# Two-layer compressed interaction network, summed over embeddings, pipelined by batch tile

A Trainium2 kernel in raw Bass, and a series of changes to it. Each change is traced through the code, then its result is given.

The kernel handles 32 tiles of 16 batch rows, with 512 columns per tile, and each compute engine runs `step` as a software pipeline in which layer 1 of the next tile comes before layer 2 of the current one. The sync engine fills three slots of `R`, `V` and `far`; the vector engine multiplies fields into the five-slot ring `z`, GPSIMD makes the `far` products in `zs` and part of layer 2 in `zp`, and the tensor engine contracts these with the weights into `acc1` and `acc2`. The scalar engine copies `V` and `Hd` into PSUM as `Vp` and `Hp`, applies bias and Relu, and sends the hidden half through two DMAs into `Hd`. Each tile has four layer 1 groups and six layer 2 groups of `z`, counted by `z_made` and `z_used`, and a product may write its ring slot once the group five earlier has been used. Order across engines comes from explicit semaphore waits, most with counts computed from the tile number.

## The reference

~~~python
import numpy as np
import jax
import jax.numpy as jnp
def _softmax(x, axis=-1):
    return jax.nn.softmax(x, axis=axis)
def _gelu(x):
    return jax.nn.gelu(x, approximate=True)
def _silu(x):
    return jax.nn.silu(x)
def _sigmoid(x):
    return jax.nn.sigmoid(x)
def _layernorm(x, axis=-1, eps=1e-05):
    m = jnp.mean(x, axis=axis, keepdims=True)
    v = jnp.var(x, axis=axis, keepdims=True)
    return (x - m) / jnp.sqrt(v + eps)
def _scatter_add(tgt, idx, src, axis=0):
    return tgt.at[idx].add(src)
def _segment_sum(src, seg, n):
    return jax.ops.segment_sum(src, seg, n)
kernel_name = 'mk_rec_standalone_d1_rec_r8_c379e7'
def setup_inputs(seed: int=0):
    np.random.seed(seed)
    _w = jnp.asarray
    def _rec_inputs():
        import jax
        import jax.numpy as jnp
        _rk = jax.random.key(seed)
        r_x = -0.000292821 + 1.00034 * jax.random.normal(jax.random.fold_in(_rk, 1), (512, 64, 32), jnp.float32)
        return r_x
    r_x = _rec_inputs()
    def _L0_rec_setup():
        import jax, jax.numpy as jnp
        import numpy as np
        B, F, E = (256, 64, 32)
        H1, H2 = (64, 64)
        def _cin_layer(x0, hidden, W, b, n_fields, h_prev):
            Wr = W.reshape(W.shape[0], n_fields, h_prev)
            z = jnp.einsum('ofh,bef,beh->boe', Wr, x0, hidden) + b[:, None]
            return jax.nn.relu(z)
        key = jax.random.key(seed)
        k_x, k_w1, k_b1, k_w2, k_b2 = jax.random.split(key, 5)
        x = jax.random.normal(k_x, (B, F, E), dtype=jnp.float32)
        lim1 = float(np.sqrt(6.0 / (F * F + 2 * H1)))
        W1 = jax.random.uniform(k_w1, (2 * H1, F * F), jnp.float32, -lim1, lim1)
        b1 = jnp.zeros((2 * H1,), jnp.float32)
        lim2 = float(np.sqrt(6.0 / (F * H1 + H2)))
        W2 = jax.random.uniform(k_w2, (H2, F * H1), jnp.float32, -lim2, lim2)
        b2 = jnp.zeros((H2,), jnp.float32)
        return {'x': x, 'W1': W1, 'b1': b1, 'W2': W2, 'b2': b2}
    _L0_rec_all = _L0_rec_setup()
    _L0_rec_in = {k: v for k, v in _L0_rec_all.items() if k in ('W1', 'b1', 'W2', 'b2')}
    del _L0_rec_all
    return {'r_x': r_x, 'L0_rec_W1': _L0_rec_in['W1'], 'L0_rec_b1': _L0_rec_in['b1'], 'L0_rec_W2': _L0_rec_in['W2'], 'L0_rec_b2': _L0_rec_in['b2']}
def reference(r_x, L0_rec_W1, L0_rec_b1, L0_rec_W2, L0_rec_b2):
    import jax
    import jax.numpy as jnp
    def _L0_rec_ref(x, W1, b1, W2, b2):
        import jax, jax.numpy as jnp
        import numpy as np
        B, F, E = (256, 64, 32)
        H1, H2 = (64, 64)
        def _cin_layer(x0, hidden, W, b, n_fields, h_prev):
            Wr = W.reshape(W.shape[0], n_fields, h_prev)
            z = jnp.einsum('ofh,bef,beh->boe', Wr, x0, hidden) + b[:, None]
            return jax.nn.relu(z)
        x0 = jnp.transpose(x, (0, 2, 1))
        z1 = _cin_layer(x0, x0, W1, b1, F, F)
        direct1, nxt = (z1[:, :H1, :], z1[:, H1:, :])
        hidden1 = jnp.transpose(nxt, (0, 2, 1))
        z2 = _cin_layer(x0, hidden1, W2, b2, F, H1)
        out = jnp.concatenate([direct1, z2], axis=1)
        return jnp.sum(out, axis=-1)
    y = _L0_rec_ref(r_x, L0_rec_W1, L0_rec_b1, L0_rec_W2, L0_rec_b2)
    return y
_drawn_inputs = setup_inputs
def setup_inputs(seed=0):
    import zlib
    import numpy as np
    out = dict(_drawn_inputs(seed))
    spreads = {'L0_rec_b1': (0.0, 0.1), 'L0_rec_b2': (0.0, 0.1)}
    factors = {}
    for name, (base, spread) in spreads.items():
        noise = np.random.default_rng([zlib.crc32(name.encode()), seed]).standard_normal(out[name].shape)
        drawn = base * np.exp(spread * noise) if base else spread * noise
        out[name] = jnp.asarray(drawn.astype(out[name].dtype))
    for name, factor in factors.items():
        out[name] = (out[name] * factor).astype(out[name].dtype)
    return out
~~~

## The kernel

This version passes the check below.

~~~python
import concourse.bass as bass
from concourse import mybir
from contextlib import ExitStack
F = 64
O1, O2 = 128, 64
E = 32
W = 512
BT = W // E
NT = 8
NC1, NC2 = 2, 4
G = 4
NA = NC1 * NT // G
HG = NT // G
NB = (NC2 - 1) * HG
NP = HG
RING = 5
SLOTS = 3
LEAD = NA
STEP = NA + NB
AFTER_B = 4
def build(nc, turned, dup, w1, w1_swapped, w2, partner, b1, b2, out_direct, out_second):
    f32 = mybir.dt.float32
    ALU = mybir.AluOpType
    ACT = mybir.ActivationFunctionType
    AX = mybir.AxisListType
    tiles = turned.shape[0]
    LOOPS = (tiles - 2) // SLOTS
    assert 1 + SLOTS * LOOPS == tiles - 1 and STEP % RING == 0
    ctx = ExitStack()
    with ctx:
        def sb(name, shape):
            return ctx.enter_context(nc.sbuf_tensor(name, shape, f32))
        def pb(name, shape):
            return ctx.enter_context(nc.psum_tensor(name, shape, f32))
        def sem(name):
            return ctx.enter_context(nc.semaphore(name))
        R = sb("R", [128, SLOTS, NT, W])
        V = sb("V", [128, SLOTS, NC1, W])
        far = sb("far", [32, SLOTS, 2, W])
        w1_sb = sb("w1_sb", [128, NC1 * NT + 1, O1])
        w1_sw = sb("w1_sw", [128, NC1 * NT + 1, O1])
        w2_sb = sb("w2_sb", [128, NC2 * NT, O2])
        partner_sb = sb("partner_sb", [128, 1])
        b1_sb = sb("b1_sb", [O1, 1])
        b2_sb = sb("b2_sb", [2 * O2, 1])
        z = sb("z", [128, RING, G, W])
        zp = sb("zp", [128, NP, G, W])
        zs = sb("zs", [32, SLOTS, W])
        hid = sb("hid", [128, W])
        Hd = sb("Hd", [128, SLOTS, W])
        direct = sb("direct", [64, W])
        second = sb("second", [128, W // 2])
        sum_direct = sb("sum_direct", [64, tiles, BT])
        sum_second = sb("sum_second", [128, tiles, BT // 2])
        Vp = pb("Vp", [128, NC1, W])
        Hp = pb("Hp", [128, NC2 - 1, W])
        acc1 = pb("acc1", [O1, W])
        acc2 = pb("acc2", [2 * O2, W])
        w1_loaded = sem("w1_loaded")
        w2_loaded = sem("w2_loaded")
        w1_ready = sem("w1_ready")
        r_loaded = [sem(f"r_loaded{s}") for s in range(SLOTS)]
        v_loaded = [sem(f"v_loaded{s}") for s in range(SLOTS)]
        v_ready = sem("v_ready")
        h_ready = sem("h_ready")
        hid_ready = sem("hid_ready")
        hd_loaded = sem("hd_loaded")
        direct_ready = sem("direct_ready")
        second_ready = sem("second_ready")
        direct_summed = sem("direct_summed")
        second_summed = sem("second_summed")
        z_made = sem("z_made")
        z_used = sem("z_used")
        zp_made = sem("zp_made")
        zp_used = sem("zp_used")
        zs_made = sem("zs_made")
        stored = sem("stored")
        block = ctx.enter_context(nc.Block())
        def tile(n, k):
            return SLOTS * n + k
        def times(n, k, count, more=0):
            return n * (SLOTS * count) + (k * count + more)
        def is_first(n, k):
            return isinstance(n, int) and (n, k) == (0, 0)
        def rounds(n, k):
            return n + k // SLOTS + 1
        def ahead(n, k):
            return 0 if isinstance(n, int) and tile(n, k) == tiles - 1 else NA
        def a_group(n, k, a):
            return times(n, k - 1, STEP, LEAD + a)
        def b_group(n, k, b):
            return times(n, k, STEP, LEAD + ahead(n, k) + b)
        def steps(engine, step):
            step(0, 0)
            with engine.Fori(0, LOOPS) as n:
                for k in range(1, 1 + SLOTS):
                    step(n, k)
        @block.sync
        def _(sp):
            def addresses(n, k):
                at = (times(n, k, 160 * W), times(n, k, 160 * W, 32 * W), times(n, k, 156 * W))
                return at if isinstance(n, int) else tuple(sp.snap(v) for v in at)
            def load(n, k, at):
                s = k % SLOTS
                sp.dma_start(V[:, s, :, :],
                             bass.AP(tensor=dup.tensor, offset=at[0],
                                     ap=[[W, 128], [32 * W, NC1], [1, W]])).then_inc(v_loaded[s], 16)
                sp.dma_start(far[:, s, :, :],
                             bass.AP(tensor=dup.tensor, offset=at[1],
                                     ap=[[2 * W, 32], [64 * W, 2], [1, W]])).then_inc(v_loaded[s], 16)
                sp.dma_start(R[:, s, :, :],
                             bass.AP(tensor=turned.tensor, offset=at[2],
                                     ap=[[W, 128], [4 * W, NT], [1, W]])).then_inc(r_loaded[s], 16)
            def reload(n, k):
                at = addresses(n, k)
                sp.wait_ge(z_used, b_group(n, k - SLOTS, NB))
                load(n, k, at)
            sp.dma_start(w1_sb[:], w1).then_inc(w1_loaded, 16)
            sp.dma_start(w1_sw[:], w1_swapped).then_inc(w1_loaded, 16)
            sp.dma_start(b1_sb[:], b1).then_inc(w1_loaded, 16)
            sp.dma_start(partner_sb[:], partner).then_inc(w1_loaded, 16)
            load(0, 0, addresses(0, 0))
            load(0, 1, addresses(0, 1))
            sp.dma_start(w2_sb[:], w2).then_inc(w2_loaded, 16)
            sp.dma_start(b2_sb[:], b2).then_inc(w2_loaded, 16)
            load(0, 2, addresses(0, 2))
            loads = (tiles - SLOTS) // SLOTS
            with sp.Fori(1, 1 + loads) as n:
                for k in range(SLOTS):
                    reload(n, k)
            for k in range((tiles - SLOTS) % SLOTS):
                reload(1 + loads, k)
            sp.wait_ge(direct_summed, tiles)
            sp.dma_start(out_direct, sum_direct[:]).then_inc(stored, 16)
            sp.wait_ge(second_summed, tiles)
            sp.dma_start(out_second, sum_second[:]).then_inc(stored, 16)
            sp.wait_ge(stored, 32)
        @block.scalar
        def _(act):
            def copy_v(n, k):
                act.wait_ge(v_loaded[k % SLOTS], 32 * rounds(n, k))
                nc.scalar.activation(Vp[:], V[:, k % SLOTS, :, :], ACT.Copy).then_inc(v_ready, 1)
            def turn_h(n, k):
                act.wait_ge(hd_loaded, times(n, k + 1, 32))
                s = k % SLOTS
                for c in range(1, NC2):
                    size = 64 if c == 2 else 32
                    for q in range(0, 128, size):
                        to = (q + 32 * c) % 128
                        last = nc.scalar.activation(Hp[to:to + size, c - 1, :], Hd[q:q + size, s, :], ACT.Copy)
                last.then_inc(h_ready, 1)
            def take_z1(n, k, done):
                act.wait_ge(z_used, done)
                j = tile(n, k)
                act.wait_ge(hd_loaded, times(n, k, 32))
                nc.scalar.activation(hid[64:128, :], acc1[64:128, :], ACT.Relu,
                                     bias=b1_sb[64:128, :]).then_inc(hid_ready, 1)
                act.wait_ge(direct_summed, j)
                nc.scalar.activation(direct[:], acc1[0:64, :], ACT.Relu,
                                     bias=b1_sb[0:64, :]).then_inc(direct_ready, 1)
                act.wait_ge(hid_ready, j + 1)
                for r in range(2):
                    act.dma_start(Hd[r::2, k % SLOTS, :], hid[64:128, :]).then_inc(hd_loaded, 16)
            def take_z2(n, k):
                act.wait_ge(z_used, b_group(n, k, NB))
                nc.scalar.activation(second[:], acc2[:, 0:W // 2], ACT.Relu,
                                     bias=b2_sb[:]).then_inc(second_ready, 1)
            def step(n, k):
                act.wait_ge(z_made, LEAD if is_first(n, k) else a_group(n, k, NA))
                copy_v(n, k + 1)
                if not is_first(n, k):
                    act.wait_ge(z_made, b_group(n, k - 1, NB))
                turn_h(n, k)
                if not is_first(n, k):
                    take_z2(n, k - 1)
                take_z1(n, k + 1, a_group(n, k + 1, NA))
            act.wait_ge(w1_loaded, 64)
            copy_v(0, 0)
            take_z1(0, 0, LEAD)
            act.wait_ge(w2_loaded, 32)
            steps(act, step)
            n, k = LOOPS, 1
            act.wait_ge(z_made, b_group(n, k - 1, NB))
            turn_h(n, k)
            take_z2(n, k - 1)
            act.wait_ge(second_summed, tile(n, k))
            take_z2(n, k)
        @block.vector
        def _(dve):
            def products(group, ring, other, n, k, c, half):
                if not isinstance(group, int) or group >= RING:
                    dve.wait_ge(z_used, group - RING + 1)
                s = k % SLOTS
                nc.vector.tensor_tensor(
                    z[:, ring % RING, :, :], other.unsqueeze(1).to_broadcast([128, G, W]),
                    R[:, s, half * G:(half + 1) * G, :], ALU.mult).then_inc(z_made, 1)
            def layer1(n, k, first, ring):
                dve.wait_ge(r_loaded[k % SLOTS], 16 * rounds(n, k))
                dve.wait_ge(v_ready, tile(n, k) + 1)
                for a in range(NA):
                    products(first + a, ring + a, Vp[:, NC1 - 1 - a // HG, :], n, k, a // HG, a % HG)
            def sum_z1(n, k):
                j = tile(n, k)
                dve.wait_ge(direct_ready, j + 1)
                nc.vector.tensor_reduce(sum_direct[:, bass.ds(j, 1), :].rearrange("p o b -> p (o b)"),
                                        direct[:].rearrange("p (b e) -> p b e", e=E),
                                        AX.X, ALU.add).then_inc(direct_summed, 1)
            def sum_z2(n, k):
                j = tile(n, k)
                dve.wait_ge(second_ready, j + 1)
                nc.vector.tensor_reduce(sum_second[:, bass.ds(j, 1), :].rearrange("p o b -> p (o b)"),
                                        second[:].rearrange("p (b e) -> p b e", e=E),
                                        AX.X, ALU.add).then_inc(second_summed, 1)
            def layer2(n, k):
                dve.wait_ge(h_ready, tile(n, k) + 1)
                for b in range(NB):
                    if b == AFTER_B:
                        sum_z1(n, k)
                        if not is_first(n, k):
                            sum_z2(n, k - 1)
                    products(b_group(n, k, b), LEAD + ahead(n, k) + b, Hp[:, b // HG, :], n, k, 1 + b // HG, b % HG)
            def step(n, k):
                layer1(n, k + 1, a_group(n, k + 1, 0), LEAD)
                layer2(n, k)
            dve.wait_ge(w1_loaded, 64)
            nc.vector.tensor_tensor(w1_sb[:, 1:, :], w1_sb[:, 1:, :], w1_sw[:, 1:, :], ALU.add).then_inc(w1_ready, 1)
            nc.vector.scalar_tensor_tensor(out=w1_sb[:, 0, :], in0=w1_sw[:, 0, :], scalar=partner_sb[:, 0:1],
                                           in1=w1_sb[:, 0, :], op0=ALU.mult, op1=ALU.add).then_inc(w1_ready, 1)
            layer1(0, 0, 0, 0)
            steps(dve, step)
            n, k = LOOPS, 1
            layer2(n, k)
            sum_z2(n, k)
        @block.gpsimd
        def _(pool):
            def far_products(n, k):
                pool.wait_ge(v_loaded[k % SLOTS], 32 * rounds(n, k))
                s = k % SLOTS
                nc.gpsimd.tensor_tensor(zs[:, s, :], far[:, s, 0, :], far[:, s, 1, :],
                                        ALU.mult).then_inc(zs_made, 1)
            def layer2(n, k):
                s = k % SLOTS
                pool.wait_ge(r_loaded[s], 16 * rounds(n, k))
                pool.wait_ge(hd_loaded, times(n, k + 1, 32))
                for g in range(NP):
                    if not is_first(n, k):
                        pool.wait_ge(zp_used, times(n, k - 1, NP, g + 1))
                    nc.gpsimd.tensor_tensor(
                        zp[:, g, :, :], Hd[:, s, :].unsqueeze(1).to_broadcast([128, G, W]),
                        R[:, s, g * G:(g + 1) * G, :], ALU.mult).then_inc(zp_made, 1)
            def step(n, k):
                far_products(n, k + 1)
                layer2(n, k)
            far_products(0, 0)
            steps(pool, step)
            layer2(LOOPS, 1)
        @block.tensor
        def _(pe):
            def layer1(n, k, first, ring):
                j = tile(n, k)
                pe.wait_ge(zs_made, j + 1)
                if not is_first(n, k):
                    pe.wait_ge(direct_ready, j)
                nc.tensor.matmul(acc1[:], w1_sb[0:32, NC1 * NT, :], zs[:, k % SLOTS, :],
                                 start=True, stop=False)
                for a in range(NA):
                    pe.wait_ge(z_made, first + a + 1)
                    for g in range(G):
                        last = nc.tensor.matmul(acc1[:], w1_sb[:, a * G + g, :], z[:, (ring + a) % RING, g, :],
                                                start=False, stop=(a == NA - 1 and g == G - 1))
                    last.then_inc(z_used, 1)
            def contract2(kt, products, first, final):
                for half in range(2):
                    last = nc.tensor.matmul(acc2[half * O2:(half + 1) * O2, 0:W // 2], w2_sb[:, kt, :],
                                            products[:, half * (W // 2):(half + 1) * (W // 2)],
                                            start=first, stop=final)
                return last
            def layer2(n, k):
                if not is_first(n, k):
                    pe.wait_ge(second_ready, tile(n, k))
                for b in range(NB):
                    pe.wait_ge(z_made, b_group(n, k, b + 1))
                    for g in range(G):
                        last = contract2(NT + b * G + g, z[:, (LEAD + ahead(n, k) + b) % RING, g, :],
                                         b == 0 and g == 0, b == NB - 1 and g == G - 1)
                    last.then_inc(z_used, 1)
                    if b in (2, 4):
                        p = (b - 2) // 2
                        pe.wait_ge(zp_made, times(n, k, NP, p + 1))
                        for g in range(G):
                            last = contract2(p * G + g, zp[:, p, g, :], False, False)
                        last.then_inc(zp_used, 1)
            def step(n, k):
                layer1(n, k + 1, a_group(n, k + 1, 0), LEAD)
                layer2(n, k)
            pe.wait_ge(w1_ready, 2)
            layer1(0, 0, 0, 0)
            pe.wait_ge(w2_loaded, 32)
            steps(pe, step)
            layer2(LOOPS, 1)
def kernel(r_x, L0_rec_W1, L0_rec_b1, L0_rec_W2, L0_rec_b2):
    import numpy as np
    import concourse.bacc as bacc
    from concourse import mybir
    from concourse.bass_utils import run_bass_kernel_spmd as run
    x = np.asarray(r_x)
    tiles = x.shape[0] // BT
    xt = x.reshape(tiles, BT, F, E).transpose(0, 2, 1, 3).reshape(tiles, F, W)
    row = np.arange(128 + 4 * (NT - 1))
    turned = np.ascontiguousarray(xt[:, (row // 2 + row % 2) % F, :])
    dup = np.ascontiguousarray(xt[:, ((np.arange(160) - 32) // 2) % F, :])
    i, r = np.arange(128) // 2, np.arange(128) % 2
    t = np.arange(NT)
    f = (i[:, None] + 2 * t[None, :] + r[:, None]) % F
    h = (i[:, None] - 16 * np.arange(NC2)[None, :]) % F
    ff = np.broadcast_to(f[:, None, :], (128, NC2, NT)).reshape(128, NC2 * NT)
    hh = np.broadcast_to(h[:, :, None], (128, NC2, NT)).reshape(128, NC2 * NT)
    w2 = np.asarray(L0_rec_W2).reshape(O2, F, F)
    w2 = np.ascontiguousarray(w2[:, ff, hh].transpose(1, 2, 0))
    near = np.arange(128) % 32
    f1 = np.concatenate([ff[:, :NC1 * NT], near[:, None]], axis=1)
    h1 = np.concatenate([hh[:, :NC1 * NT], near[:, None] + 32], axis=1)
    w1 = np.asarray(L0_rec_W1).reshape(O1, F, F)
    w1a = np.ascontiguousarray(w1[:, f1, h1].transpose(1, 2, 0))
    w1b = np.ascontiguousarray(w1[:, h1, f1].transpose(1, 2, 0))
    arrays = {
        "turned": turned, "dup": dup, "w1": w1a, "w1_swapped": w1b, "w2": w2,
        "partner": (np.arange(128) % 2).astype(np.float32).reshape(128, 1),
        "b1": np.asarray(L0_rec_b1).reshape(O1, 1).copy(),
        "b2": np.tile(np.asarray(L0_rec_b2).reshape(O2, 1), (2, 1)),
    }
    nc = bacc.Bacc("TRN2", target_bir_lowering=False, num_devices=1)
    f32 = mybir.dt.float32
    args = [nc.dram_tensor(name, a.shape, f32, kind="ExternalInput").ap() for name, a in arrays.items()]
    out_direct = nc.dram_tensor("out_direct", (O2, tiles, BT), f32, kind="ExternalOutput").ap()
    out_second = nc.dram_tensor("out_second", (2 * O2, tiles, BT // 2), f32, kind="ExternalOutput").ap()
    build(nc, *args, out_direct, out_second)
    result = run(nc, [arrays], core_ids=[0]).results[0]
    direct = result["out_direct"].reshape(O2, tiles * BT)
    second = result["out_second"].reshape(2, O2, tiles, BT // 2).transpose(1, 2, 0, 3).reshape(O2, tiles * BT)
    return np.ascontiguousarray(np.concatenate([direct, second], axis=0).T)
~~~

## The check

Each version is built for the chip and then run in the instruction-level simulator with its race detector on. The run must end, and the outputs must be finite and agree with the reference within bounds. A version can fail by a data race (a PSUM bank conflict among them), a semaphore race, a deadlock, NaN or inf, wrong values, a read of memory that it has not written, or a refusal by the build. The simulator fills memory that was never written with NaN and refuses most reads of bytes that still belong to an earlier tile.

## Change 1, to the kernel above

~~~diff
--- before.py
+++ after.py
@@ -112,8 +112,12 @@
                              bass.AP(tensor=turned.tensor, offset=at[2],
                                      ap=[[W, 128], [4 * W, NT], [1, W]])).then_inc(r_loaded[s], 16)
             def reload(n, k):
+                made, made_pool = b_group(n, k - SLOTS, NB), times(n, k - SLOTS + 1, NP)
+                if not isinstance(n, int):
+                    made, made_pool = sp.snap(made), sp.snap(made_pool)
                 at = addresses(n, k)
-                sp.wait_ge(z_used, b_group(n, k - SLOTS, NB))
+                sp.wait_ge(z_made, made)
+                sp.wait_ge(zp_made, made_pool)
                 load(n, k, at)
             sp.dma_start(w1_sb[:], w1).then_inc(w1_loaded, 16)
             sp.dma_start(w1_sw[:], w1_swapped).then_inc(w1_loaded, 16)
~~~

`reload` now waits on `z_made` and `zp_made`, with counts snapped inside the loop, where it waited on `z_used`. Two things are to be checked: whether these counts cover every read of the slot's `R`, `V` and `far` by the vector, scalar and GPSIMD engines, and whether each rewrite of `zs` and `Hd` still follows the last read of the tile `SLOTS` earlier.

For tile j, `made` is 10(j − 3) + 14 and `made_pool` is 2(j − 2). The vector engine's last read of tile j − 3 in `R` is group 10(j − 3) + 13, so `made` covers it. `copy_v` reads `V` and raises `v_ready`, for which `layer1` waits before its products, so `made` covers `V` too. GPSIMD runs `far_products` of a tile before `layer2` of that tile; each core works in queue order, so the tile's second `zp_made` follows the reads of `far` and `R`.

Group 10(j − 3) + 13 itself waits for `z_used` of 10(j − 3) + 9, the first layer 2 group of tile j − 3. The Trainium skill's page "PSUM — Partial Sum Buffer" states that matmuls complete in program order, so the `zs` matmul is over before the load, and `far_products` waits for that load. `take_z1` of tile j waits for `z_used` of 10(j − 1) + 8. By then tile j − 3 has passed `h_ready`, raised by `turn_h`, and the `zp_made` wait for 2(j − 2), so both readers of `Hd` have finished.

Verdict: it passes the check.

Result: the version passed the check.

## Change 2, on top of change 1

~~~diff
--- before.py
+++ after.py
@@ -74,6 +74,7 @@
         zp_made = sem("zp_made")
         zp_used = sem("zp_used")
         zs_made = sem("zs_made")
+        zs_used = sem("zs_used")
         stored = sem("stored")
         block = ctx.enter_context(nc.Block())
         def tile(n, k):
@@ -84,12 +85,10 @@
             return isinstance(n, int) and (n, k) == (0, 0)
         def rounds(n, k):
             return n + k // SLOTS + 1
-        def ahead(n, k):
-            return 0 if isinstance(n, int) and tile(n, k) == tiles - 1 else NA
         def a_group(n, k, a):
             return times(n, k - 1, STEP, LEAD + a)
         def b_group(n, k, b):
-            return times(n, k, STEP, LEAD + ahead(n, k) + b)
+            return times(n, k, STEP, LEAD + NA + b)
         def steps(engine, step):
             step(0, 0)
             with engine.Fori(0, LOOPS) as n:
@@ -163,10 +162,16 @@
                 nc.scalar.activation(direct[:], acc1[0:64, :], ACT.Relu,
                                      bias=b1_sb[0:64, :]).then_inc(direct_ready, 1)
                 act.wait_ge(hid_ready, j + 1)
+                act.wait_ge(zp_made, pool_free(n, k))
                 for r in range(2):
                     act.dma_start(Hd[r::2, k % SLOTS, :], hid[64:128, :]).then_inc(hd_loaded, 16)
+            def pool_free(n, k):
+                if isinstance(n, int) and tile(n, k) < SLOTS:
+                    return 0
+                return times(n, k - SLOTS + 1, NP)
             def take_z2(n, k):
                 act.wait_ge(z_used, b_group(n, k, NB))
+                act.wait_ge(second_summed, tile(n, k))
                 nc.scalar.activation(second[:], acc2[:, 0:W // 2], ACT.Relu,
                                      bias=b2_sb[:]).then_inc(second_ready, 1)
             def step(n, k):
@@ -187,7 +192,6 @@
             act.wait_ge(z_made, b_group(n, k - 1, NB))
             turn_h(n, k)
             take_z2(n, k - 1)
-            act.wait_ge(second_summed, tile(n, k))
             take_z2(n, k)
         @block.vector
         def _(dve):
@@ -222,7 +226,7 @@
                         sum_z1(n, k)
                         if not is_first(n, k):
                             sum_z2(n, k - 1)
-                    products(b_group(n, k, b), LEAD + ahead(n, k) + b, Hp[:, b // HG, :], n, k, 1 + b // HG, b % HG)
+                    products(b_group(n, k, b), LEAD + NA + b, Hp[:, b // HG, :], n, k, 1 + b // HG, b % HG)
             def step(n, k):
                 layer1(n, k + 1, a_group(n, k + 1, 0), LEAD)
                 layer2(n, k)
@@ -239,6 +243,8 @@
         def _(pool):
             def far_products(n, k):
                 pool.wait_ge(v_loaded[k % SLOTS], 32 * rounds(n, k))
+                if not isinstance(n, int) or tile(n, k) >= SLOTS:
+                    pool.wait_ge(zs_used, tile(n, k) - SLOTS + 1)
                 s = k % SLOTS
                 nc.gpsimd.tensor_tensor(zs[:, s, :], far[:, s, 0, :], far[:, s, 1, :],
                                         ALU.mult).then_inc(zs_made, 1)
@@ -266,7 +272,7 @@
                 if not is_first(n, k):
                     pe.wait_ge(direct_ready, j)
                 nc.tensor.matmul(acc1[:], w1_sb[0:32, NC1 * NT, :], zs[:, k % SLOTS, :],
-                                 start=True, stop=False)
+                                 start=True, stop=False).then_inc(zs_used, 1)
                 for a in range(NA):
                     pe.wait_ge(z_made, first + a + 1)
                     for g in range(G):
@@ -285,7 +291,7 @@
                 for b in range(NB):
                     pe.wait_ge(z_made, b_group(n, k, b + 1))
                     for g in range(G):
-                        last = contract2(NT + b * G + g, z[:, (LEAD + ahead(n, k) + b) % RING, g, :],
+                        last = contract2(NT + b * G + g, z[:, (LEAD + NA + b) % RING, g, :],
                                          b == 0 and g == 0, b == NB - 1 and g == G - 1)
                     last.then_inc(z_used, 1)
                     if b in (2, 4):
~~~

The change removes `ahead`, puts `NA` in its place, and adds waits on `zs_used`, `zp_made` and `second_summed` before `zs`, `Hd` and `second` are rewritten. Two things are to be checked: whether `z_made` and `z_used` reach the counts `b_group` gives for tile `tiles - 1`, and whether each added wait is met by work that does not itself depend on the waiting engine.

Layer 1 makes 4 groups for each of 32 tiles and layer 2 makes 6, so `z_made` and `z_used` can each reach 320. Tile 31 has no following `layer1`, and 314 groups exist when its `layer2` starts. `b_group` now gives it groups 318 to 323. Its first product waits for `z_used` of 318 − 5 + 1 = 314, which tile 30 supplies, and `z_made` becomes 315. The second waits for `z_used` of 315. The tensor engine's first `z_made` wait in this `layer2` is for 319, and the 315th `z_used` stands after it.

The added waits do not close a circle. `zs_used` for tile j comes from `layer1` of tile j − 3, `zp_made` from GPSIMD's `layer2` of tile j − 3, and `second_summed` from `sum_z2` of tile j − 1; of the waiting engine's own work, each needs only what comes earlier.

What remains is the pair at tile 31: the tensor engine wants four more products, and the vector engine wants one more use. The scalar engine's last `take_z2` asks for `z_used` of 324, beyond the 320 increments. The program stops there.

Verdict: it deadlocks.

Result: the version deadlocked.

~~~text
DeadlockException: Deadlock detected!
simulate(): machine quiescent with 48 timeline(s) still parked — deadlock:
  core 0 I-1204: parked on DeviceAcquire { device: Engine { engine: PE, component: WAIT_STAGE }, role: OTHER, parts: DeviceParts { mask: 65535, mode: 0 } }
  core 0 I-1204: parked on SemWait { wait: SyncWait { sync_type: semaphore, id: 117, ant_name: Some("z_made"), wait_mode: sem_ge_imm, wait_value: Some(319), wait_reg: None }, receive_overhead_ns: 29 }
  core 0 I-1205: parked on DeviceAcquire { device: Engine { engine: PE, component: WAIT_STAGE }, role: OTHER, parts: DeviceParts { mask: 65535, mode: 0 } }
  core 0 I-1206: parked on DeviceAcquire { device: Engine { engine: PE, component: WAIT_STAGE }, role: OTHER, parts: DeviceParts { mask: 65535, mode: 0 } }
[cut]
~~~

## Change 3, on top of change 1

~~~diff
--- before.py
+++ after.py
@@ -74,6 +74,7 @@
         zp_made = sem("zp_made")
         zp_used = sem("zp_used")
         zs_made = sem("zs_made")
+        zs_used = sem("zs_used")
         stored = sem("stored")
         block = ctx.enter_context(nc.Block())
         def tile(n, k):
@@ -163,10 +164,16 @@
                 nc.scalar.activation(direct[:], acc1[0:64, :], ACT.Relu,
                                      bias=b1_sb[0:64, :]).then_inc(direct_ready, 1)
                 act.wait_ge(hid_ready, j + 1)
+                act.wait_ge(zp_made, pool_free(n, k))
                 for r in range(2):
                     act.dma_start(Hd[r::2, k % SLOTS, :], hid[64:128, :]).then_inc(hd_loaded, 16)
+            def pool_free(n, k):
+                if isinstance(n, int) and tile(n, k) < SLOTS:
+                    return 0
+                return times(n, k - SLOTS + 1, NP)
             def take_z2(n, k):
                 act.wait_ge(z_used, b_group(n, k, NB))
+                act.wait_ge(second_summed, tile(n, k))
                 nc.scalar.activation(second[:], acc2[:, 0:W // 2], ACT.Relu,
                                      bias=b2_sb[:]).then_inc(second_ready, 1)
             def step(n, k):
@@ -187,7 +194,6 @@
             act.wait_ge(z_made, b_group(n, k - 1, NB))
             turn_h(n, k)
             take_z2(n, k - 1)
-            act.wait_ge(second_summed, tile(n, k))
             take_z2(n, k)
         @block.vector
         def _(dve):
@@ -239,6 +245,8 @@
         def _(pool):
             def far_products(n, k):
                 pool.wait_ge(v_loaded[k % SLOTS], 32 * rounds(n, k))
+                if not isinstance(n, int) or tile(n, k) >= SLOTS:
+                    pool.wait_ge(zs_used, tile(n, k) - SLOTS + 1)
                 s = k % SLOTS
                 nc.gpsimd.tensor_tensor(zs[:, s, :], far[:, s, 0, :], far[:, s, 1, :],
                                         ALU.mult).then_inc(zs_made, 1)
@@ -266,7 +274,7 @@
                 if not is_first(n, k):
                     pe.wait_ge(direct_ready, j)
                 nc.tensor.matmul(acc1[:], w1_sb[0:32, NC1 * NT, :], zs[:, k % SLOTS, :],
-                                 start=True, stop=False)
+                                 start=True, stop=False).then_inc(zs_used, 1)
                 for a in range(NA):
                     pe.wait_ge(z_made, first + a + 1)
                     for g in range(G):
~~~

The change adds waits on `zs_used`, `zp_made` and `second_summed` before `zs`, `Hd` and `second` are rewritten, and drops the separate `second_summed` wait at the end. Two things are to be checked: whether each added wait can be met without the waiting engine's later work, and whether the counts in `far_products`, `pool_free` and `take_z2` name the last reader of the slot being rewritten.

`far_products` of tile j waits for `zs_used` of j − 2, raised by `layer1` of tile j − 3, which needs `zs_made` of j − 2 from GPSIMD's call three tiles back. `take_z1` of tile j waits for `zp_made` of 2(j − 2). It has already waited for `z_used` of 10(j − 1) + 8, and the tensor engine passed that `zp_made` count in `layer2` of tile j − 3. `take_z2` of tile j waits for `second_summed` of j. Its `z_used` wait covers the product at b = 5, which follows `sum_z2` of tile j − 1 on the vector queue. Each wait rests on earlier work.

One matmul per tile reads `zs` and raises `zs_used` once, so j − 2 names tile j − 3. `Hd` is read by two GPSIMD products per tile, and 2(j − 2) is the second one of tile j − 3; `turn_h` of that tile raised `h_ready` before the groups under the `z_used` wait. `second` is read by `sum_z2` alone, and j increments end with tile j − 1. For tile 31 `take_z2` itself asks for 31, the count of the dropped line.

Verdict: it passes the check.

Result: the version passed the check.

## Change 4, on top of change 3

~~~diff
--- before.py
+++ after.py
@@ -113,12 +113,8 @@
                              bass.AP(tensor=turned.tensor, offset=at[2],
                                      ap=[[W, 128], [4 * W, NT], [1, W]])).then_inc(r_loaded[s], 16)
             def reload(n, k):
-                made, made_pool = b_group(n, k - SLOTS, NB), times(n, k - SLOTS + 1, NP)
-                if not isinstance(n, int):
-                    made, made_pool = sp.snap(made), sp.snap(made_pool)
                 at = addresses(n, k)
-                sp.wait_ge(z_made, made)
-                sp.wait_ge(zp_made, made_pool)
+                sp.wait_ge(z_used, b_group(n, k - SLOTS, NB))
                 load(n, k, at)
             sp.dma_start(w1_sb[:], w1).then_inc(w1_loaded, 16)
             sp.dma_start(w1_sw[:], w1_swapped).then_inc(w1_loaded, 16)
~~~

`reload` goes back to a single wait on `z_used`, in place of the waits on `z_made` and `zp_made`, and the snapped counts go. Two things are to be checked: whether the last `z_used` increment of a tile follows every GPSIMD read of its `R` and `far`, and whether `z_used` reaches that count without needing the load that `reload` holds back.

For tile j the count is 10(j − 3) + 14, the increment at b = 5 in the tensor engine's `layer2` of tile j − 3. At b = 4 that engine waits for `zp_made` of 2(j − 3) + 2, so both GPSIMD products that read `R` are complete. In `layer1` of the same tile it waits for `zs_made` of j − 2, raised by the instruction that reads `far`. The Trainium skill's page "TensorE: Matmul & The Clock Gate" states that matmuls start and complete in program order, so the increment follows both. The wait for `z_made` at b = 5 covers the vector engine's reads of `R`, and `v_ready` before them covers `V`.

On the vector, GPSIMD and tensor engines step t handles layer 1 of tile t + 1 and layer 2 of tile t; on the scalar engine it runs `copy_v` and `take_z1` of tile t + 1, `turn_h` of tile t and `take_z2` of tile t − 1. The count is the end of step j − 3, which uses loads up to tile j − 2. Load j is first read in step j − 1, by `copy_v`, `far_products` and `layer1`. The sync engine issues loads 0 to 2 with no wait, and `reload` of tiles j − 2 and j − 1 asks for smaller counts. The held load is never needed for its own release.

Verdict: it passes the check.

Result: the version passed the check.

## Change 5, to the kernel above

~~~diff
--- before.py
+++ after.py
@@ -74,6 +74,7 @@
         zp_made = sem("zp_made")
         zp_used = sem("zp_used")
         zs_made = sem("zs_made")
+        zs_used = sem("zs_used")
         stored = sem("stored")
         block = ctx.enter_context(nc.Block())
         def tile(n, k):
@@ -183,7 +184,6 @@
             act.wait_ge(z_made, b_group(n, k - 1, NB))
             turn_h(n, k)
             take_z2(n, k - 1)
-            act.wait_ge(second_summed, tile(n, k))
             take_z2(n, k)
         @block.vector
         def _(dve):
@@ -235,6 +235,8 @@
         def _(pool):
             def far_products(n, k):
                 pool.wait_ge(v_loaded[k % SLOTS], 32 * rounds(n, k))
+                if not isinstance(n, int) or tile(n, k) >= SLOTS:
+                    pool.wait_ge(zs_used, tile(n, k) - SLOTS + 1)
                 s = k % SLOTS
                 nc.gpsimd.tensor_tensor(zs[:, s, :], far[:, s, 0, :], far[:, s, 1, :],
                                         ALU.mult).then_inc(zs_made, 1)
~~~

The change declares `zs_used`, makes `far_products` wait on it inside the loop, and removes the `second_summed` wait before the last `take_z2`. Two things are to be checked: whether the last `take_z2` writes `second` only after `sum_z2` has read the preceding tile's values, and whether `zs_used` is raised to each count for which `far_products` waits.

The last `take_z2` waits for `z_used` of `b_group(LOOPS, 1, NB)`, which is 320. The tensor engine gives it after `z_made` of 320, the product at b = 5 of tile 31. The vector engine runs `sum_z2` of tile 30 at `b == AFTER_B`, before the products at b = 4 and 5. The Trainium skill's page "PSUM — Partial Sum Buffer" calls the VectorE queue strict FIFO, so `second` has been read when it is rewritten. This place holds.

`zs_used` occurs on two lines, its declaration and `pool.wait_ge(zs_used, tile(n, k) - SLOTS + 1)`. The matmul that reads `zs` ends in `start=True, stop=False)`, so the count stays 0. Tile 2, the first in the loop, asks for 0 and passes; tile 3 asks for 1 and GPSIMD stops. `zs_made` stays at 3, and the tensor engine's `layer1` of tile 3 asks for 4. `z_used` then stands at 4 + 10 + 10 = 24. The vector engine makes groups 24 to 28 and stops before group 29, which needs 25; `take_z1` of tile 3 needs 28, and `reload` of tile 5 needs 34. No engine can go on.

Verdict: it deadlocks.

Result: the version deadlocked.

~~~text
DeadlockException: Deadlock detected!
simulate(): machine quiescent with 7 timeline(s) still parked — deadlock:
  The program has branches, so an instruction said to be still to come may never run.
  Core 0: PL is stuck at I-629 (TensorTensor, kernel.py:241): zs_used (Sem122) is 0 and must be >= 1. Nothing found on this core adds to it.
  Core 0: ACT is stuck at I-259 (EventSemaphore, just before kernel.py:157): z_used (Sem118) is 24 and must be >= 28. PE I-812 (Matmult, kernel.py:271) adds 1 on each pass of its loop, and PE is stuck in that loop at I-930; 35 more instructions would add to it.
[cut]
~~~
